# A change to a kernel

A Trainium2 kernel in raw Bass. Each change is traced through the code before it is run; then its result is given, and at the end why.

## The inputs

From the reference program:

~~~python
kernel_name = 'mk_seq_postln_d1_jaxref_r2_486bb3'
~~~

The reference program's inputs, by name, type and shape:

~~~text
L0_attn_x: float32 [8, 1024, 512]
L0_attn_W_in: float32 [512, 2048]
L0_attn_b_in: float32 [2048]
L0_attn_conv_w: float32 [1024, 1, 4]
L0_attn_conv_b: float32 [1024]
L0_attn_A: float32 [1024, 16]
L0_attn_C: float32 [1024, 16]
L0_attn_Dp: float32 [1024]
L0_attn_W_out: float32 [1024, 512]
L0_attn_b_out: float32 [512]
L0_ffn_ln_gamma: float32 [512]
L0_ffn_ln_beta: float32 [512]
L0_ffn_fc1_q: int32 [512, 2048]
L0_ffn_fc1_scales: float32 [4, 2048]
L0_ffn_fc1_bias: float32 [2048]
L0_ffn_fc2_q: int32 [2048, 512]
L0_ffn_fc2_scales: float32 [16, 512]
L0_ffn_fc2_bias: float32 [512]
~~~

## The kernel

This version passes the check below. Parts that the changes do not touch are left out, as marked.

~~~python
from contextlib import ExitStack
import concourse.bass as bass
from concourse import mybir
F32 = mybir.dt.float32
F16 = mybir.dt.float16
I32 = mybir.dt.int32
ALU = mybir.AluOpType
ACT = mybir.ActivationFunctionType
P = 128
B, L, D = 8, 1024, 512
E, NS, KC = 1024, 16, 4
F, G = 2048, 128
T = 64
TOK = B * T
CHUNKS = L // T
TT = TOK // P
KD, KE, KF = D // P, E // P, F // P
PAD = KC - 1
W_SCALE = 64.0
C_SCALE = 16.0
GATE_SCALE = 2.0 * C_SCALE
EPS = 1e-5
COL_BIN = 0
COL_CW = COL_BIN + 2 * KE
COL_CB = COL_CW + KE * KC
COL_DP = COL_CB + KE
COL_GAM = COL_DP + KE
COL_BET = COL_GAM + KD
# ... lines 29 to 31 left out
NPAR = COL_S2 + KF * KD
LAG = 2
STEPS = KF + LAG
ACT_K = KF // 2
SEL_W = 2 * P - NS
STEP_U = 6
STEP_SEL = 8
STEP_CHAIN = 9
CHAIN_PER = 6
STEP_R2 = 0
STEP_OUT = 5
STEP_X1B = 11
STEP_XB = 16
STEP_PREP = 15
R_LOOP = (4, CHUNKS - 1)
def chain_in_a(s):
    if s < STEP_CHAIN:
        return 0, 0
    return (s - STEP_CHAIN) * CHAIN_PER, (s - STEP_CHAIN + 1) * CHAIN_PER
CHAIN_B = (STEPS - STEP_CHAIN) * CHAIN_PER
def on_dve(k, m):
    return m < 2 or (m == 2 and k >= ACT_K)
def n_zdve(k, m):
    return 2 * k + max(0, k - ACT_K) + m + 1
def n_zact(k, m):
    return 2 * k + (m - 2) + 1 if k < ACT_K else 2 * ACT_K + (k - ACT_K) + 1
def n_zadd(k, m):
    return n_zact(k, m) - 2
N_ZDVE, N_ZACT, N_ZADD = n_zdve(KF - 1, 2), n_zact(KF - 1, 3), n_zadd(KF - 1, 3)
def seq_block_kernel(nc, xT_d, x_d, win_d, wout_d, q1_d, q2_d, par_d, bout_d, b2_d, a_d, ct_d,
                     selu_d, selh_d, ident_d, out_d):
    ctx = ExitStack()
    with ctx:
        def sb(name, shape, dt):
            return ctx.enter_context(nc.sbuf_tensor(name, shape, dt))
        def sem(name):
            return ctx.enter_context(nc.semaphore(name))
        win = sb("win", [P, 2, KD, 2 * E], F16)
        wout = sb("wout", [P, 2, KE, D], F16)
        q1 = sb("q1", [P, KD, F], F16)
        q2 = sb("q2", [P, KF, D], F16)
# ... lines 73 to 80 left out
        bout = sb("bout", [P, D], F32)
        b2h = sb("b2h", [P, D], F32)
        neg_half = sb("neg_half", [P, TT], F32)
        xT_raw = sb("xT_raw", [P, KD, TOK], F32)
        xT = sb("xT", [P, 2, KD, TOK], F16)
        xp = sb("xp", [P, KE, B, PAD + T], F32)
        xc = sb("xc", [P, KE, B, T], F32)
        conv_acc = sb("conv_acc", [P, 2, B, T], F32)
        u_part = conv_acc[:, 0, :, :].rearrange("p b t -> p (b t)")
        u_sb = sb("u_sb", [P, T], F32)
        h_sb = sb("h_sb", [P, 1 + T], F32)
        h_hi = sb("h_hi", [P, T], F16)
# ... lines 93 to 111 left out
        acc_bank = [ctx.enter_context(nc.psum_tensor(f"acc{n}", [P, 512], F32)) for n in range(4)]
        work = [ctx.enter_context(nc.psum_tensor(f"work{n}", [P, 512], F32)) for n in range(4)]
        FC1_BANK, FC2_BANK, MISC, ZBANK = (0, 1, 2, 0), (1, 2, 0, 1), 2, 3
        s_par = sem("params_loaded")
        s_const = sem("consts_loaded")
        s_stage = [sem(f"stage_loaded{n}") for n in range(2)]
        s_wconv_hi = sem("weights_hi_part")
        s_wconv = sem("weights_converted")
        s_wq = sem("ffn_converted")
        s_setup = sem("setup_done")
        s_pool0 = sem("pool_setup")
        s_ct = sem("ct_step")
        s_xraw = sem("xT_loaded")
        s_xhi = sem("xT_hi")
        s_xlo = sem("xT_lo_dve")
        s_xlo2 = sem("xT_lo_pool")
        s_xres_in = sem("x_loaded")
        s_xb = sem("x_plus_bias")
        s_xp_ps = sem("xp_psum")
        s_xp = sem("xp_ready")
        s_conv = sem("conv_step")
# ... lines 133 to 135 left out
        s_U_ps = sem("u_psum")
# ... lines 137 to 142 left out
        s_z_ps = sem("z_psum")
# ... lines 144 to 178 left out
        stage = [x1b[:, :, :].rearrange("p a b -> p (a b)"), ffn_tmp[:, :, :].rearrange("p a b -> p (a b)")]
        ct_raw = zT[0:3 * NS, 0:2, :].rearrange("p a b -> p (a b)")
        def wait(eng, s, chunk, per, n):
            v = chunk * per + n
            if isinstance(v, int) and v <= 0:
                return
            eng.wait_ge(s, v)
        def col(c):
            return par[:, c:c + 1]
        def heads(ap):
            return ap.rearrange("p (b t) -> p b t", b=B)
        def prep_m(r):
            return 2 * r if not isinstance(r, int) or r < CHUNKS else 2 * r - 1
        def prep_f(r):
            return 2 * r - 1 if not isinstance(r, int) or r > 0 else 0
        class Round:
            def __init__(self, r):
                known = isinstance(r, int)
                self.r, self.f, self.m, self.b, self.d = r, r, r - 1, r - 2, r - 3
                self.has_f, self.has_m, self.has_b, self.has_d = (
                    not known or 0 <= r - n < CHUNKS for n in range(4))
                self.has_next = not known or r + 1 < CHUNKS
        def rounds(eng, body):
            for r in range(R_LOOP[0]):
                body(Round(r))
            with eng.Fori(*R_LOOP) as r:
                body(Round(r))
            for r in range(R_LOOP[1], CHUNKS + 3):
                body(Round(r))
        PIECES = [("win_x", 0), ("win_x", 1), ("win_z", 0), ("win_z", 1), ("wout", 0), ("wout", 1)] \
            + [("q1", g) for g in range(4)] + [("q2", g) for g in range(4)]
        N_FLOAT = 6
        def stage_src(kind, n):
            if kind == "win_x":
                return win_d[:, 2 * n:2 * n + 2, 0:E]
# ... lines 214 to 220 left out
        block = ctx.enter_context(nc.Block())
        @block.sync
        def _(sp):
            def load_xT(c):
                sp.dma_start(xT_raw[:, :, :], xT_d[c]).then_inc(s_xraw, 16)
            def load_piece(n):
                kind, k = PIECES[n]
                if n >= N_FLOAT + 2:
                    sp.wait_ge(s_wq, n - 2 - N_FLOAT + 1)
                elif n >= 2:
                    sp.wait_ge(s_wconv, n - 2 + 1)
                dst = stage[n % 2]
                if n >= N_FLOAT:
                    dst = dst.bitcast(I32)
                src = stage_src(kind, k)
                if kind != "q1":
                    dst = dst.rearrange("p (a b) -> p a b", a=src.shape[1])
                sp.dma_start(dst, src).then_inc(s_stage[n % 2], 16)
            def raw_used(q):
                wait(sp, s_xhi, q, 4, 4)
                wait(sp, s_xlo, q, 2, 2)
                wait(sp, s_xlo2, q, 2, 2)
            sp.dma_start(par[:, :], par_d).then_inc(s_par, 16)
            load_piece(0)
            load_xT(0)
            load_piece(1)
            for dst, src in ((a_sb[:, :, :], a_d), (selu[:, :], selu_d), (selh[:, :, :, :], selh_d),
                             (ct_raw, ct_d), (ident[:, :], ident_d), (bout[:, :], bout_d), (b2h[:, :], b2_d)):
                sp.dma_start(dst, src).then_inc(s_const, 16)
            for n in range(2, N_FLOAT):
                load_piece(n)
            def body(R):
                if R.has_m:
                    raw_used(prep_f(R.r) if R.has_f else prep_m(R.r - 1))
                    load_xT(R.m)
                if R.has_next:
                    raw_used(prep_m(R.r) if R.has_m else prep_f(R.r))
                    load_xT(R.r + 1)
                if not R.has_m and R.has_f:
                    for n in range(N_FLOAT, len(PIECES)):
                        load_piece(n)
                if R.has_d:
                    wait(sp, s_on, R.d, 4, 4)
                    sp.dma_start(out_d[R.d], x1b[:, :, :]).then_inc(s_out, 16)
                if R.has_m:
                    wait(sp, s_x1b, R.b, 4, 4)
                    sp.dma_start(xr[:, :, :], x_d[R.m]).then_inc(s_xres_in, 16)
            rounds(sp, body)
            sp.wait_ge(s_out, 16 * CHUNKS)
        @block.scalar
        def _(act):
            def x_hi(q, k):
                if k == 0:
                    wait(act, s_xraw, q, 16, 16)
                nc.scalar.activation(xT[:, 0, k, :], xT_raw[:, k, :], ACT.Copy).then_inc(s_xhi, 1)
            def xp_evac(c, e):
                wait(act, s_xp_ps, c, 8, e + 1)
                wait(act, s_xc, c - 1, 8, e + 1)
                nc.scalar.activation(xp[:, e, :, PAD:PAD + T], heads(work[(ZBANK, 0)[e % 2]][:, :]), ACT.Identity,
                                     bias=col(COL_BIN + e), scale=1.0 / W_SCALE).then_inc(s_xp, 1)
            def xc_copy(c, e):
                wait(act, s_conv, c, 5 * KE, 10 * (e // 2) + 9 + e % 2)
                wait(act, s_v, c - 1, 8, e + 1)
                nc.scalar.activation(xc[:, e, :, :], xp[:, e, :, PAD:PAD + T], ACT.Copy).then_inc(s_xc, 1)
            def ln_apply(c, n, t, dst, src, done):
                wait(act, s_nm[n], c, 1, 1)
                nc.scalar.activation(dst[:, t, :], src[:, t, :], ACT.Identity, bias=nmr[:, n, t:t + 1],
                                     scale=rstd[:, n, t:t + 1]).then_inc(done, 1)
# ... lines 289 to 347 left out
            def h3_evac(c):
                wait(act, s_h_ps, c, 1, 1)
                wait(act, s_c_ps, c - 1, 8, 8)
                nc.scalar.activation(h3[:, :], work[MISC][0:3 * NS, :], ACT.Copy).then_inc(s_h3, 1)
            def gate_tanh(c, e):
                wait(act, s_z_ps, c, 8, e + 1)
                wait(act, s_y, c, 8, e)
                nc.scalar.activation(gth[:, :], work[ZBANK][:, :], ACT.Tanh,
                                     bias=bz_half[:, e:e + 1], scale=0.5 / W_SCALE).then_inc(s_th, 1)
            def body(R):
                if R.has_m:
                    for t in range(CHAIN_B, T):
                        h_step(R.m, t)
                for e in range(KE):
                    if R.has_f:
                        xp_evac(R.f, e)
                    if R.has_b and e == 1:
                        for t in range(TT):
                            ln_apply(R.b, 0, t, xr, xr, s_x1)
                    if R.has_b and e == 4:
                        for t in range(TT):
                            if t == 0:
                                wait(act, s_flo, R.d, KF, KF)
                            ln_apply(R.b, 1, t, nrm, xr, s_n)
                    if R.has_m and e == 4:
                        h3_evac(R.m)
                    if R.has_b and e == 5:
                        for k in range(KD):
                            nT_evac(R.b, k)
                if R.has_m:
                    if R.has_f:
                        wait(act, s_xp_ps, R.f, 8, 8)
                    else:
                        wait(act, s_z_ps, R.m - 1, 8, 8)
                    for k in range(KD):
                        x_hi(prep_m(R.r), k)
                for s in range(STEPS):
                    if R.has_b and s < KF:
                        fc1_first(R.b, s)
                    if R.has_f and s == STEP_U + 1:
                        u_part_evac(R.f)
                    if R.has_f and s == STEP_SEL + 1:
                        carry(R.f)
                        u_evac(R.f)
                    a, z = chain_in_a(s) if R.has_f else (0, 0)
                    if R.has_b and 1 <= s <= KF:
                        silu(R.b, s - 1)
                    for t in range(a, z):
                        h_step(R.f, t)
                    if R.has_b and s >= LAG:
                        for m in range(2, KD):
                            if not on_dve(s - LAG, m):
                                fc2_read(R.b, s - LAG, m)
                    if R.has_m and (s == 0 or (s % 2 == 1 and s < 2 * KE - 1)):
                        gate_tanh(R.m, (s + 1) // 2)
                    if R.has_f and s % 2 == 0 and 2 <= s:
                        xc_copy(R.f, s // 2 - 1)
                    if R.has_d and s == STEP_OUT:
                        for t in range(TT):
                            ln_apply(R.d, 2, t, x1b, x1b, s_on)
                    if R.has_next and s == STEP_PREP:
                        if R.has_m:
                            wait(act, s_z_ps, R.m, 8, 8)
                        else:
                            wait(act, s_xp_ps, R.f, 8, 8)
                        for k in range(KD):
                            x_hi(prep_f(R.r + 1), k)
            nc.scalar.preload_act_table_set("silu_and_others")
            for k in range(KD):
                x_hi(0, k)
            act.wait_ge(s_par, 16)
            act.wait_ge(s_setup, 4)
            rounds(act, body)
        @block.vector
        def _(dve):
            def setup():
                dve.wait_ge(s_par, 16)
                nc.vector.tensor_scalar(bz_half[:, :], par[:, COL_BIN + KE:COL_BIN + 2 * KE], 0.5, None,
                                        ALU.mult).then_inc(s_setup, 1)
                nc.vector.memset(xp[:, :, :, 0:PAD], 0.0).then_inc(s_setup, 1)
                nc.vector.memset(h_sb[:, T:T + 1], 0.0).then_inc(s_setup, 1)
                nc.vector.tensor_scalar(dp_sc[:, :], par[:, COL_DP:COL_DP + KE], C_SCALE, None,
                                        ALU.mult).then_inc(s_setup, 1)
            def setup_ct():
                dve.wait_ge(s_const, 16 * 7)
                nc.vector.tensor_scalar(ct3[:, :], ct_raw, C_SCALE, None, ALU.mult).then_inc(s_ct, 1)
                dve.wait_ge(s_ct, 1)
                lo = slice(2 * NS, 3 * NS)
                nc.vector.scalar_tensor_tensor(ct3[lo, :], ct_raw[lo, :], C_SCALE, ct3[lo, :],
                                               ALU.mult, ALU.subtract).then_inc(s_ct, 1)
            def split_piece(n):
                kind, k = PIECES[n]
                dve.wait_ge(s_stage[n % 2], 16 * (n // 2 + 1))
                if kind == "wout":
                    hi, lo = (wout[:, q, 4 * k:4 * k + 4, :] for q in range(2))
                    raw = stage[n % 2].rearrange("p (a b) -> p a b", a=4)
                else:
                    at = 0 if kind == "win_x" else E
                    hi, lo = (win[:, q, 2 * k:2 * k + 2, at:at + E] for q in range(2))
                    raw = stage[n % 2].rearrange("p (a b) -> p a b", a=2)
                nc.vector.tensor_scalar(hi, raw, W_SCALE, None, ALU.mult).then_inc(s_wconv_hi, 1)
                dve.wait_ge(s_wconv_hi, n + 1)
                nc.vector.scalar_tensor_tensor(lo, raw, W_SCALE, hi, ALU.mult, ALU.subtract)\
                    .then_inc(s_wconv, 1)
            def x_lo(q, k):
                wait(dve, s_xhi, q, 4, k + 1)
                nc.vector.tensor_tensor(xT[:, 1, k, :], xT_raw[:, k, :], xT[:, 0, k, :], ALU.subtract)\
                    .then_inc(s_xlo, 1)
            def conv_step(c, pair, j):
                per, at = 5 * KE, 10 * pair
                for i in range(2):
                    e = 2 * pair + i
                    x, acc = xp[:, e], conv_acc[:, i]
                    if j == 0:
                        wait(dve, s_xp, c, 8, e + 1)
                        if pair > 0:
                            wait(dve, s_conv, c, per, at - 1 + i)
                        else:
                            wait(dve, s_U_ps, c - 1, 1, 1)
                        nc.vector.tensor_scalar(acc, x[:, :, 0:T], col(COL_CW + KC * e), col(COL_CB + e),
                                                ALU.mult, ALU.add).then_inc(s_conv, 1)
                        continue
                    wait(dve, s_conv, c, per, at + 2 * j - 1 + i)
                    if j < KC - 1:
                        nc.vector.scalar_tensor_tensor(acc, x[:, :, j:j + T], col(COL_CW + KC * e + j), acc,
                                                       ALU.mult, ALU.add).then_inc(s_conv, 1)
                    elif j == KC - 1:
                        nc.vector.tensor_copy(x[:, :, 0:PAD], x[:, :, T:T + PAD]).then_inc(s_conv, 1)
                    else:
                        nc.vector.scalar_tensor_tensor(x[:, :, PAD:PAD + T], x[:, :, PAD:PAD + T],
                                                       col(COL_CW + KC * e + PAD), acc,
                                                       ALU.mult, ALU.add).then_inc(s_conv, 1)
            def ln_stats(c, n, src, src_sem, t):
                wait(dve, src_sem, c, 4, t + 1)
                nc.vector.bn_stats(stats[:, n, t, :], src[:, t, :]).then_inc(s_st[n], 1)
            def ln_finish(c, n):
                for t in range(TT):
                    dve.wait_ge(s_setup, 4)
                    wait(dve, s_st[n], c, 4, t + 1)
                    nc.vector.bn_aggr(mv[:, n, t, :], stats[:, n, t, :]).then_inc(s_mv[n], 1)
                wait(dve, s_mv[n], c, 4, 4)
                nc.vector.tensor_scalar(veps[:, n, :], mv[:, n, :, 1], EPS, None, ALU.add).then_inc(s_ve[n], 1)
            def ln_shift(c, n):
                wait(dve, s_rs[n], c, 1, 1)
                nc.vector.scalar_tensor_tensor(nmr[:, n, :], mv[:, n, :, 0], -1.0, rstd[:, n, :],
                                               ALU.mult, ALU.mult).then_inc(s_nm[n], 1)
# ... lines 494 to 498 left out
            def residual2(c, t):
                wait(dve, s_zt_ps, c, 4, t + 1)
                wait(dve, s_x1b, c, 4, t + 1)
                nc.vector.scalar_tensor_tensor(x1b[:, t, :], acc_bank[t][:, :], 0.5,
                                               x1b[:, t, :], ALU.mult, ALU.add).then_inc(s_r2, 1)
            def nT_lo(c, k):
                wait(dve, s_nt, c, 4, k + 1)
                nc.vector.tensor_tensor(nT[:, 1, k, :], tmp[:, k % 2, :], nT[:, 0, k, :], ALU.subtract)\
                    .then_inc(s_nlo, 1)
# ... lines 508 to 531 left out
            def h_parts(c):
                wait(dve, s_h, c, T + 1, T + 1)
                wait(dve, s_h_ps, c - 1, 1, 1)
                nc.vector.tensor_copy(h_hi[:, :], h_sb[:, 1:T + 1]).then_inc(s_hhi, 1)
                wait(dve, s_hhi, c, 1, 1)
                nc.vector.tensor_tensor(h_lo[:, :], h_sb[:, 1:T + 1], h_hi[:, :], ALU.subtract).then_inc(s_hlo, 1)
# ... lines 538 to 544 left out
            def gate(c, e):
# ... lines 546 to 554 left out
                else:
                    wait(dve, s_ok, c - 1, KE - 1, KE - 2 + e)
                nc.vector.tensor_copy(y_ring[:, e % 3, 0, :], gy[:, :]).then_inc(s_yhi, 1)
            def body(R):
                if R.has_b:
                    for t in range(TT):
                        residual(R.b, t)
                        ln_stats(R.b, 0, xr, s_r, t)
                    ln_finish(R.b, 0)
                if R.has_m:
                    h_parts(R.m)
                if R.has_b:
                    ln_shift(R.b, 0)
                if R.has_f:
                    for j in range(5):
                        conv_step(R.f, 0, j)
                if R.has_b:
                    for t in range(TT):
                        ln_stats(R.b, 1, xr, s_x1, t)
                    ln_finish(R.b, 1)
                    ln_shift(R.b, 1)
                if R.has_f:
                    for j in range(5):
                        conv_step(R.f, 1, j)
                if R.has_b:
                    for k in range(KD):
                        nT_lo(R.b, k)
                if R.has_m:
                    for k in (0, 2):
                        x_lo(prep_m(R.r), k)
                for s in range(STEPS):
                    if R.has_m and (s == 1 or (s % 2 == 0 and 2 <= s < 2 * KE)):
                        gate_v(R.m, s // 2)
                    if R.has_b and s < KF:
                        fc1_groups(R.b, s)
                    if R.has_f and s < 5:
                        conv_step(R.f, 2 + 2 * s // 5, 2 * s % 5)
                    if R.has_b and s >= LAG:
                        for m in range(3):
                            if on_dve(s - LAG, m):
                                fc2_add(R.b, s - LAG, m)
                    if R.has_m and (s == 1 or (s % 2 == 0 and 2 <= s < 2 * KE)):
                        gate(R.m, s // 2)
                    if R.has_f and s < 5:
                        conv_step(R.f, 2 + (2 * s + 1) // 5, (2 * s + 1) % 5)
                    if R.has_d and STEP_R2 <= s < STEP_R2 + TT:
                        residual2(R.d, s - STEP_R2)
                        ln_stats(R.d, 2, x1b, s_r2, s - STEP_R2)
                        if s == STEP_R2 + TT - 1:
                            ln_finish(R.d, 2)
                    if R.has_d and s == STEP_R2 + TT:
                        ln_shift(R.d, 2)
                    if R.has_next and s == STEP_PREP + 1:
                        for k in (0, 2):
                            x_lo(prep_f(R.r + 1), k)
            setup()
            for n in range(2):
                split_piece(n)
            for k in (0, 2):
                x_lo(0, k)
            for n in range(2, N_FLOAT):
                split_piece(n)
            setup_ct()
            rounds(dve, body)
        @block.gpsimd
        def _(pool):
            def x_lo(q, k):
                wait(pool, s_xhi, q, 4, k + 1)
                nc.gpsimd.tensor_tensor(xT[:, 1, k, :], xT_raw[:, k, :], xT[:, 0, k, :], ALU.subtract)\
                    .then_inc(s_xlo2, 1)
            def x_bias(c, t):
                wait(pool, s_xres_in, c, 16, 16)
                nc.gpsimd.tensor_tensor(xr[:, t, :], xr[:, t, :], bout[:, :], ALU.add).then_inc(s_xb, 1)
            def ln_rstd(c, n):
                wait(pool, s_ve[n], c, 1, 1)
                nc.gpsimd.tensor_tensor(rstd[:, n, :], veps[:, n, :], neg_half[:, :], ALU.pow)\
                    .then_inc(s_rs[n], 1)
            def x1_bias(c, t):
                wait(pool, s_x1, c, 4, t + 1)
                wait(pool, s_out, c - 1, 16, 16)
                nc.gpsimd.tensor_tensor(x1b[:, t, :], xr[:, t, :], b2h[:, :], ALU.add).then_inc(s_x1b, 1)
            def silu_lo(c, s):
                wait(pool, s_fhi, c, KF, s + 1)
                nc.gpsimd.tensor_tensor(f_ring[:, s % 3, 1, :], fs[:, s % 2, :], f_ring[:, s % 3, 0, :],
                                        ALU.subtract).then_inc(s_flo, 1)
            def fc2_add(c, k, m):
                wait(pool, s_za, c, N_ZACT, n_zact(k, m))
                if k >= 2:
                    wait(pool, s_zp, c, N_ZADD, n_zadd(k - 1, m))
                nc.gpsimd.tensor_tensor(zT[:, m, :], zT[:, m, :], tmp[:, m - 2, :], ALU.add).then_inc(s_zp, 1)
            def y_lo(c, e):
                wait(pool, s_yhi, c, 8, e + 1)
                nc.gpsimd.tensor_tensor(y_ring[:, e % 3, 1, :], gy[:, :], y_ring[:, e % 3, 0, :],
                                        ALU.subtract).then_inc(s_ylo, 1)
            def body(R):
                if R.has_b:
                    ln_rstd(R.b, 0)
                    ln_rstd(R.b, 1)
                if R.has_m:
                    for k in (1, 3):
                        x_lo(prep_m(R.r), k)
                if R.has_f and not R.has_m:
                    for n in range(N_FLOAT, len(PIECES)):
                        kind, g = PIECES[n]
                        pool.wait_ge(s_stage[n % 2], 16 * (n // 2 + 1))
                        raw = stage[n % 2].bitcast(I32)
                        dst = q1[:, g, :]
                        if kind == "q2":
                            raw, dst = raw.rearrange("p (a b) -> p a b", a=4), q2[:, 4 * g:4 * g + 4, :]
                        nc.gpsimd.tensor_scalar(dst, raw, -128.0, 1.0, ALU.add, ALU.mult).then_inc(s_wq, 1)
                for s in range(STEPS):
                    if R.has_b and 1 <= s <= KF:
                        silu_lo(R.b, s - 1)
                    if R.has_m and (s == 1 or (s % 2 == 0 and 2 <= s < 2 * KE)):
                        y_lo(R.m, s // 2)
                    if R.has_b and s > LAG:
                        for m in range(2, KD):
                            if not on_dve(s - LAG, m):
                                fc2_add(R.b, s - LAG, m)
                    if R.has_d and s == STEP_R2 + TT - 1:
                        ln_rstd(R.d, 2)
                    if R.has_b and STEP_X1B <= s < STEP_X1B + TT:
                        x1_bias(R.b, s - STEP_X1B)
                    if R.has_m and s >= STEP_XB:
                        for t in (2 * (s - STEP_XB), 2 * (s - STEP_XB) + 1):
                            x_bias(R.m, t)
                    if R.has_next and s == STEP_PREP + 1:
                        for k in (1, 3):
                            x_lo(prep_f(R.r + 1), k)
            nc.gpsimd.memset(neg_half[:, :], -0.5).then_inc(s_pool0, 1)
            for k in (1, 3):
                x_lo(0, k)
            pool.wait_ge(s_const, 16 * 7)
            nc.gpsimd.tensor_scalar(b2h[:, :], b2h[:, :], 0.5, 0.0, ALU.mult, ALU.add).then_inc(s_pool0, 1)
            pool.wait_ge(s_pool0, 2)
            rounds(pool, body)
        @block.tensor
        def _(pe):
            def three(out, lhs_hi, lhs_lo, rhs_hi, rhs_lo, start, stop):
                nc.tensor.matmul(out, lhs_hi, rhs_hi, start=start, stop=False)
                nc.tensor.matmul(out, lhs_hi, rhs_lo, start=False, stop=False)
                return nc.tensor.matmul(out, lhs_lo, rhs_hi, start=False, stop=stop)
            def xT_ready(q, k):
                wait(pe, s_xhi, q, 4, k + 1)
                if k % 2 == 0:
                    wait(pe, s_xlo, q, 2, k // 2 + 1)
                else:
                    wait(pe, s_xlo2, q, 2, k // 2 + 1)
            def in_proj(out, e, k):
                w = slice(e * P, (e + 1) * P)
                return three(out, win[:, 0, k, w], win[:, 1, k, w], xT[:, 0, k, :], xT[:, 1, k, :],
                             k == 0, k == KD - 1)
            def x_proj(R, e):
                if e >= 2:
                    wait(pe, s_xp, R.f, 8, e - 1)
                elif e == 0:
                    wait(pe, s_th, R.b, 8, 8)
                elif R.has_d:
                    wait(pe, s_zd, R.d, N_ZDVE, N_ZDVE)
                for k in range(KD):
                    if e == 0:
                        xT_ready(prep_f(R.r), k)
                    mm = in_proj(work[(ZBANK, 0)[e % 2]][:, :], e, k)
                mm.then_inc(s_xp_ps, 1)
            def turn_back(R, t):
                wait(pe, s_zd, R.d, N_ZDVE, N_ZDVE)
                wait(pe, s_zp, R.d, N_ZADD, N_ZADD)
                if R.has_b:
                    wait(pe, s_r, R.b, 4, t + 1)
                else:
                    wait(pe, s_r2, R.d - 1, 4, 4)
                for k in range(KD):
                    mm = nc.tensor.transpose(acc_bank[t][:, k * P:(k + 1) * P], zT[:, k, t * P:(t + 1) * P],
                                             ident[:, :])
                mm.then_inc(s_zt_ps, 1)
            def norm_T(R, k):
                if k == 0:
                    wait(pe, s_n, R.b, 4, 4)
                    if R.has_d:
                        wait(pe, s_za, R.d, N_ZACT, N_ZACT)
                elif k == 1:
                    if R.has_m:
                        wait(pe, s_h3, R.m, 1, 1)
                    else:
                        wait(pe, s_v, R.b, 8, 8)
                        wait(pe, s_zd, R.d, N_ZDVE, N_ZDVE)
                else:
                    wait(pe, s_nt, R.b, 4, k - 1)
                for t in range(TT):
                    mm = nc.tensor.transpose(work[1 + k % 2][:, t * P:(t + 1) * P], nrm[:, t, k * P:(k + 1) * P],
                                             ident[:, :])
                mm.then_inc(s_nt_ps, 1)
# ... lines 747 to 836 left out
            def h_select(R):
# ... lines 838 to 843 left out
                for b in range(B):
# ... lines 845 to 847 left out
                    mm = nc.tensor.matmul(o, selh[:, 1, b, :], h_lo[:, :], start=False, stop=b == B - 1,
                                          skip_group_check=True)
                mm.then_inc(s_h_ps, 1)
            def z_proj(R, e, k):
                if k == 0:
# ... lines 853 to 855 left out
                        wait(pe, s_xp, R.f, 8, 7)
                    else:
                        wait(pe, s_th, R.b, 8, 8)
                if e == 0:
                    xT_ready(prep_m(R.r), k)
                mm = in_proj(work[ZBANK][:, :], KE + e, k)
                if k == KD - 1:
                    mm.then_inc(s_z_ps, 1)
            def ch_proj(R, e):
                if e == 0:
# ... lines 866 to 874 left out
            def out_proj(R, k, t):
# ... lines 876 to 887 left out
                if k == KE - 1:
                    mm.then_inc(s_o_ps, 1)
                elif t == TT - 1:
                    mm.then_inc(s_ok, 1)
            def body(R):
                for e in range(KE):
                    if R.has_f:
                        x_proj(R, e)
                    if R.has_m and e == 3:
                        h_select(R)
                    if R.has_b and e == 5:
                        for k in range(KD):
                            norm_T(R, k)
                    if R.has_d and e == 6:
                        for t in range(TT):
                            turn_back(R, t)
                for i in range(2):
                    products(R, 0, i)
                if R.has_m:
                    for k in range(KD):
                        z_proj(R, 0, k)
                    ch_proj(R, 0)
                for e in range(1, KE + 1):
                    for i in range(4):
                        if R.has_m and e < KE:
                            z_proj(R, e, i)
                        products(R, 2 * e - 1, i)
                    if R.has_m and e < KE:
                        ch_proj(R, e)
                    for i in range(4):
                        if R.has_m and e >= 2:
                            out_proj(R, e - 2, i)
                        products(R, 2 * e, i)
                    if R.has_f and 2 * e == STEP_U:
                        u_proj(R)
                    if R.has_f and 2 * e == STEP_SEL:
                        u_select(R)
                for i in range(4):
                    if R.has_m:
                        out_proj(R, KE - 1, i)
                    products(R, STEPS - 1, i)
            pe.wait_ge(s_wconv, 2)
            pe.wait_ge(s_const, 16 * 7)
            body(Round(0))
            pe.wait_ge(s_wconv, N_FLOAT)
            pe.wait_ge(s_ct, 2)
            pe.wait_ge(s_wq, len(PIECES) - N_FLOAT)
            for r in range(1, R_LOOP[0]):
                body(Round(r))
            with pe.Fori(*R_LOOP) as r:
                body(Round(r))
            for r in range(R_LOOP[1], CHUNKS + 3):
                body(Round(r))
def kernel(**inputs):
# ... lines 942 to 951 left out
    A = v["L0_attn_A"]
# ... lines 953 to 985 left out
    for name, a in arrays.items():
        a = np.ascontiguousarray(a)
        feed[f"{name}_dram"] = a
        args.append(nc.dram_tensor(f"{name}_dram", a.shape, mybir.dt.from_np(a.dtype), kind="ExternalInput").ap())
    args.append(nc.dram_tensor("out_dram", (CHUNKS, P, TT, D), F32, kind="ExternalOutput").ap())
# ... lines 991 to 995 left out
~~~

## The check

Each version is built for the chip and then run in the instruction-level simulator with its race detector on. The run must end, and the outputs must be finite and agree with the reference within bounds. A version can fail by a data race, a semaphore race, a deadlock, NaN or inf, wrong values, a read of memory that it has not written, or a refusal by the build. The simulator fills memory that was never written with NaN and refuses most reads of bytes that still belong to an earlier tile. The race detector takes semaphore waits and drains, with what follows from them, as order. Queue order serves between TensorE's matmuls and transposes, except in the row-tile case below; on another engine it does not order a compute instruction's write after an earlier compute instruction's read, whatever the distance. It also counts as data races, when nothing orders them, two engines on one PSUM bank and 32-partition quadrant, reads included; two matmuls from different row tiles of one tiling mode into one bank and quadrant; and two Pool instructions in which different Q7 cores both read or both write the same 16 partitions, the cores being counted from each operand's start partition. A wait on an engine's compute instruction covers its earlier compute instructions. Most reads of SBUF or PSUM bytes last written under another tensor's name are refused, padding included.

## Change 1, to the kernel above

~~~diff
--- before.py
+++ after.py
@@ -34,21 +34,27 @@
 STEPS = KF + LAG
 ACT_K = KF // 2
 SEL_W = 2 * P - NS
-STEP_U = 6
-STEP_SEL = 8
-STEP_CHAIN = 9
-CHAIN_PER = 6
+CONV_B = 13
+CONV_A = {0: 2, 1: 1, 3: 1, 5: 2, 7: 1}
+STEP_U = 8
+STEP_SEL = 10
+STEP_CHAIN = 11
+CHAIN_PER = 8
 STEP_R2 = 0
 STEP_OUT = 5
-STEP_X1B = 11
-STEP_XB = 16
-STEP_PREP = 15
-R_LOOP = (4, CHUNKS - 1)
+STEP_X1B = 7
+STEP_XB = 13
+STEP_PREP = 14
+STEP_PREP2 = 16
+R_LOOP = (4, CHUNKS - 2)
 def chain_in_a(s):
     if s < STEP_CHAIN:
         return 0, 0
-    return (s - STEP_CHAIN) * CHAIN_PER, (s - STEP_CHAIN + 1) * CHAIN_PER
-CHAIN_B = (STEPS - STEP_CHAIN) * CHAIN_PER
+    return min(T, (s - STEP_CHAIN) * CHAIN_PER), min(T, (s - STEP_CHAIN + 1) * CHAIN_PER)
+CHAIN_B = min(T, (STEPS - STEP_CHAIN) * CHAIN_PER)
+def conv_in_a(s):
+    a = CONV_B + sum(CONV_A.get(q, 0) for q in range(s))
+    return [divmod(n, 5) for n in range(a, a + CONV_A.get(s, 0))]
 def on_dve(k, m):
     return m < 2 or (m == 2 and k >= ACT_K)
 def n_zdve(k, m):
@@ -81,11 +87,11 @@
         bout = sb("bout", [P, D], F32)
         b2h = sb("b2h", [P, D], F32)
         neg_half = sb("neg_half", [P, TT], F32)
-        xT_raw = sb("xT_raw", [P, KD, TOK], F32)
-        xT = sb("xT", [P, 2, KD, TOK], F16)
+        xT_ring = sb("xT_ring", [P, 2, 2, KD, TOK], F16)
         xp = sb("xp", [P, KE, B, PAD + T], F32)
         xc = sb("xc", [P, KE, B, T], F32)
         conv_acc = sb("conv_acc", [P, 2, B, T], F32)
+        xT_raw = conv_acc[:, :, :, :].rearrange("p a b t -> p a (b t)")
         u_part = conv_acc[:, 0, :, :].rearrange("p b t -> p (b t)")
         u_sb = sb("u_sb", [P, T], F32)
         h_sb = sb("h_sb", [P, 1 + T], F32)
@@ -123,8 +129,7 @@
         s_ct = sem("ct_step")
         s_xraw = sem("xT_loaded")
         s_xhi = sem("xT_hi")
-        s_xlo = sem("xT_lo_dve")
-        s_xlo2 = sem("xT_lo_pool")
+        s_xlo = sem("xT_lo")
         s_xres_in = sem("x_loaded")
         s_xb = sem("x_plus_bias")
         s_xp_ps = sem("xp_psum")
@@ -187,13 +192,12 @@
             return par[:, c:c + 1]
         def heads(ap):
             return ap.rearrange("p (b t) -> p b t", b=B)
-        def prep_m(r):
-            return 2 * r if not isinstance(r, int) or r < CHUNKS else 2 * r - 1
-        def prep_f(r):
-            return 2 * r - 1 if not isinstance(r, int) or r > 0 else 0
         class Round:
-            def __init__(self, r):
+            def __init__(self, r, odd=None):
                 known = isinstance(r, int)
+                odd = r % 2 if known else odd
+                self.first, self.second = known and r == 0, known and r == 1
+                self.slot_f, self.slot_m = odd, 1 - odd
                 self.r, self.f, self.m, self.b, self.d = r, r, r - 1, r - 2, r - 3
                 self.has_f, self.has_m, self.has_b, self.has_d = (
                     not known or 0 <= r - n < CHUNKS for n in range(4))
@@ -201,8 +205,9 @@
         def rounds(eng, body):
             for r in range(R_LOOP[0]):
                 body(Round(r))
-            with eng.Fori(*R_LOOP) as r:
-                body(Round(r))
+            with eng.Fori(*R_LOOP, 2) as r:
+                body(Round(r, 0))
+                body(Round(r + 1, 1))
             for r in range(R_LOOP[1], CHUNKS + 3):
                 body(Round(r))
         PIECES = [("win_x", 0), ("win_x", 1), ("win_z", 0), ("win_z", 1), ("wout", 0), ("wout", 1)] \
@@ -221,8 +226,13 @@
         block = ctx.enter_context(nc.Block())
         @block.sync
         def _(sp):
-            def load_xT(c):
-                sp.dma_start(xT_raw[:, :, :], xT_d[c]).then_inc(s_xraw, 16)
+            def load_xT(c, half):
+                if half == 0:
+                    wait(sp, s_U_ps, c - 1, 1, 1)
+                else:
+                    wait(sp, s_xhi, c, 4, 2)
+                    wait(sp, s_xlo, c, 4, 2)
+                sp.dma_start(xT_raw, xT_d[c][:, 2 * half:2 * half + 2, :]).then_inc(s_xraw, 16)
             def load_piece(n):
                 kind, k = PIECES[n]
                 if n >= N_FLOAT + 2:
@@ -236,43 +246,40 @@
                 if kind != "q1":
                     dst = dst.rearrange("p (a b) -> p a b", a=src.shape[1])
                 sp.dma_start(dst, src).then_inc(s_stage[n % 2], 16)
-            def raw_used(q):
-                wait(sp, s_xhi, q, 4, 4)
-                wait(sp, s_xlo, q, 2, 2)
-                wait(sp, s_xlo2, q, 2, 2)
             sp.dma_start(par[:, :], par_d).then_inc(s_par, 16)
+            load_xT(0, 0)
             load_piece(0)
-            load_xT(0)
+            load_xT(0, 1)
             load_piece(1)
             for dst, src in ((a_sb[:, :, :], a_d), (selu[:, :], selu_d), (selh[:, :, :, :], selh_d),
                              (ct_raw, ct_d), (ident[:, :], ident_d), (bout[:, :], bout_d), (b2h[:, :], b2_d)):
                 sp.dma_start(dst, src).then_inc(s_const, 16)
-            for n in range(2, N_FLOAT):
-                load_piece(n)
             def body(R):
-                if R.has_m:
-                    raw_used(prep_f(R.r) if R.has_f else prep_m(R.r - 1))
-                    load_xT(R.m)
-                if R.has_next:
-                    raw_used(prep_m(R.r) if R.has_m else prep_f(R.r))
-                    load_xT(R.r + 1)
-                if not R.has_m and R.has_f:
+                if R.first:
+                    for n in range(2, N_FLOAT):
+                        load_piece(n)
+                if R.second:
                     for n in range(N_FLOAT, len(PIECES)):
                         load_piece(n)
                 if R.has_d:
                     wait(sp, s_on, R.d, 4, 4)
                     sp.dma_start(out_d[R.d], x1b[:, :, :]).then_inc(s_out, 16)
+                if R.has_next:
+                    load_xT(R.r + 1, 0)
                 if R.has_m:
                     wait(sp, s_x1b, R.b, 4, 4)
                     sp.dma_start(xr[:, :, :], x_d[R.m]).then_inc(s_xres_in, 16)
+                if R.has_next:
+                    load_xT(R.r + 1, 1)
             rounds(sp, body)
             sp.wait_ge(s_out, 16 * CHUNKS)
         @block.scalar
         def _(act):
-            def x_hi(q, k):
-                if k == 0:
-                    wait(act, s_xraw, q, 16, 16)
-                nc.scalar.activation(xT[:, 0, k, :], xT_raw[:, k, :], ACT.Copy).then_inc(s_xhi, 1)
+            def x_hi(c, slot, k):
+                if k % 2 == 0:
+                    wait(act, s_xraw, c, 32, 16 * (k // 2 + 1))
+                    wait(act, s_z_ps, c - 2, 8, 8)
+                nc.scalar.activation(xT_ring[:, slot, 0, k, :], xT_raw[:, k % 2, :], ACT.Copy).then_inc(s_xhi, 1)
             def xp_evac(c, e):
                 wait(act, s_xp_ps, c, 8, e + 1)
                 wait(act, s_xc, c - 1, 8, e + 1)
@@ -361,26 +368,19 @@
                 for e in range(KE):
                     if R.has_f:
                         xp_evac(R.f, e)
-                    if R.has_b and e == 1:
+                    if R.has_b and e == 2:
                         for t in range(TT):
                             ln_apply(R.b, 0, t, xr, xr, s_x1)
-                    if R.has_b and e == 4:
+                    if R.has_m and e == 3:
+                        h3_evac(R.m)
+                    if R.has_b and e == 5:
                         for t in range(TT):
                             if t == 0:
                                 wait(act, s_flo, R.d, KF, KF)
                             ln_apply(R.b, 1, t, nrm, xr, s_n)
-                    if R.has_m and e == 4:
-                        h3_evac(R.m)
-                    if R.has_b and e == 5:
-                        for k in range(KD):
+                    if R.has_b and e in (5, 6):
+                        for k in (2 * (e - 5), 2 * (e - 5) + 1):
                             nT_evac(R.b, k)
-                if R.has_m:
-                    if R.has_f:
-                        wait(act, s_xp_ps, R.f, 8, 8)
-                    else:
-                        wait(act, s_z_ps, R.m - 1, 8, 8)
-                    for k in range(KD):
-                        x_hi(prep_m(R.r), k)
                 for s in range(STEPS):
                     if R.has_b and s < KF:
                         fc1_first(R.b, s)
@@ -405,16 +405,13 @@
                     if R.has_d and s == STEP_OUT:
                         for t in range(TT):
                             ln_apply(R.d, 2, t, x1b, x1b, s_on)
-                    if R.has_next and s == STEP_PREP:
-                        if R.has_m:
-                            wait(act, s_z_ps, R.m, 8, 8)
-                        else:
-                            wait(act, s_xp_ps, R.f, 8, 8)
-                        for k in range(KD):
-                            x_hi(prep_f(R.r + 1), k)
+                    for half in range(2):
+                        if R.has_next and s == (STEP_PREP, STEP_PREP2)[half]:
+                            for k in (2 * half, 2 * half + 1):
+                                x_hi(R.r + 1, R.slot_m, k)
             nc.scalar.preload_act_table_set("silu_and_others")
             for k in range(KD):
-                x_hi(0, k)
+                x_hi(0, 0, k)
             act.wait_ge(s_par, 16)
             act.wait_ge(s_setup, 4)
             rounds(act, body)
@@ -449,10 +446,6 @@
                 dve.wait_ge(s_wconv_hi, n + 1)
                 nc.vector.scalar_tensor_tensor(lo, raw, W_SCALE, hi, ALU.mult, ALU.subtract)\
                     .then_inc(s_wconv, 1)
-            def x_lo(q, k):
-                wait(dve, s_xhi, q, 4, k + 1)
-                nc.vector.tensor_tensor(xT[:, 1, k, :], xT_raw[:, k, :], xT[:, 0, k, :], ALU.subtract)\
-                    .then_inc(s_xlo, 1)
             def conv_step(c, pair, j):
                 per, at = 5 * KE, 10 * pair
                 for i in range(2):
@@ -463,7 +456,8 @@
                         if pair > 0:
                             wait(dve, s_conv, c, per, at - 1 + i)
                         else:
-                            wait(dve, s_U_ps, c - 1, 1, 1)
+                            wait(dve, s_xhi, c, 4, 4)
+                            wait(dve, s_xlo, c, 4, 4)
                         nc.vector.tensor_scalar(acc, x[:, :, 0:T], col(COL_CW + KC * e), col(COL_CB + e),
                                                 ALU.mult, ALU.add).then_inc(s_conv, 1)
                         continue
@@ -555,6 +549,10 @@
                 else:
                     wait(dve, s_ok, c - 1, KE - 1, KE - 2 + e)
                 nc.vector.tensor_copy(y_ring[:, e % 3, 0, :], gy[:, :]).then_inc(s_yhi, 1)
+            def conv_b(R, a, z):
+                if R.has_f:
+                    for n in range(a, z):
+                        conv_step(R.f, *divmod(n, 5))
             def body(R):
                 if R.has_b:
                     for t in range(TT):
@@ -565,38 +563,37 @@
                     h_parts(R.m)
                 if R.has_b:
                     ln_shift(R.b, 0)
-                if R.has_f:
-                    for j in range(5):
-                        conv_step(R.f, 0, j)
+                conv_b(R, 0, 2)
                 if R.has_b:
                     for t in range(TT):
                         ln_stats(R.b, 1, xr, s_x1, t)
                     ln_finish(R.b, 1)
+                conv_b(R, 2, 3)
+                if R.has_b:
                     ln_shift(R.b, 1)
-                if R.has_f:
-                    for j in range(5):
-                        conv_step(R.f, 1, j)
+                conv_b(R, 3, 8)
                 if R.has_b:
-                    for k in range(KD):
+                    for k in range(2):
                         nT_lo(R.b, k)
-                if R.has_m:
-                    for k in (0, 2):
-                        x_lo(prep_m(R.r), k)
+                conv_b(R, 8, 10)
+                if R.has_b:
+                    for k in range(2, KD):
+                        nT_lo(R.b, k)
+                conv_b(R, 10, CONV_B)
                 for s in range(STEPS):
                     if R.has_m and (s == 1 or (s % 2 == 0 and 2 <= s < 2 * KE)):
                         gate_v(R.m, s // 2)
                     if R.has_b and s < KF:
                         fc1_groups(R.b, s)
-                    if R.has_f and s < 5:
-                        conv_step(R.f, 2 + 2 * s // 5, 2 * s % 5)
                     if R.has_b and s >= LAG:
                         for m in range(3):
                             if on_dve(s - LAG, m):
                                 fc2_add(R.b, s - LAG, m)
                     if R.has_m and (s == 1 or (s % 2 == 0 and 2 <= s < 2 * KE)):
                         gate(R.m, s // 2)
-                    if R.has_f and s < 5:
-                        conv_step(R.f, 2 + (2 * s + 1) // 5, (2 * s + 1) % 5)
+                    if R.has_f:
+                        for pair, j in conv_in_a(s):
+                            conv_step(R.f, pair, j)
                     if R.has_d and STEP_R2 <= s < STEP_R2 + TT:
                         residual2(R.d, s - STEP_R2)
                         ln_stats(R.d, 2, x1b, s_r2, s - STEP_R2)
@@ -604,24 +601,20 @@
                             ln_finish(R.d, 2)
                     if R.has_d and s == STEP_R2 + TT:
                         ln_shift(R.d, 2)
-                    if R.has_next and s == STEP_PREP + 1:
-                        for k in (0, 2):
-                            x_lo(prep_f(R.r + 1), k)
+                if R.first:
+                    for n in range(2, N_FLOAT):
+                        split_piece(n)
+                    setup_ct()
             setup()
             for n in range(2):
                 split_piece(n)
-            for k in (0, 2):
-                x_lo(0, k)
-            for n in range(2, N_FLOAT):
-                split_piece(n)
-            setup_ct()
             rounds(dve, body)
         @block.gpsimd
         def _(pool):
-            def x_lo(q, k):
-                wait(pool, s_xhi, q, 4, k + 1)
-                nc.gpsimd.tensor_tensor(xT[:, 1, k, :], xT_raw[:, k, :], xT[:, 0, k, :], ALU.subtract)\
-                    .then_inc(s_xlo2, 1)
+            def x_lo(c, slot, k):
+                wait(pool, s_xhi, c, 4, k + 1)
+                nc.gpsimd.tensor_tensor(xT_ring[:, slot, 1, k, :], xT_raw[:, k % 2, :], xT_ring[:, slot, 0, k, :],
+                                        ALU.subtract).then_inc(s_xlo, 1)
             def x_bias(c, t):
                 wait(pool, s_xres_in, c, 16, 16)
                 nc.gpsimd.tensor_tensor(xr[:, t, :], xr[:, t, :], bout[:, :], ALU.add).then_inc(s_xb, 1)
@@ -646,23 +639,21 @@
                 wait(pool, s_yhi, c, 8, e + 1)
                 nc.gpsimd.tensor_tensor(y_ring[:, e % 3, 1, :], gy[:, :], y_ring[:, e % 3, 0, :],
                                         ALU.subtract).then_inc(s_ylo, 1)
+            def ffn_weights(n):
+                kind, g = PIECES[n]
+                pool.wait_ge(s_stage[n % 2], 16 * (n // 2 + 1))
+                raw = stage[n % 2].bitcast(I32)
+                dst = q1[:, g, :]
+                if kind == "q2":
+                    raw, dst = raw.rearrange("p (a b) -> p a b", a=4), q2[:, 4 * g:4 * g + 4, :]
+                nc.gpsimd.tensor_scalar(dst, raw, -128.0, 1.0, ALU.add, ALU.mult).then_inc(s_wq, 1)
             def body(R):
                 if R.has_b:
                     ln_rstd(R.b, 0)
                     ln_rstd(R.b, 1)
-                if R.has_m:
-                    for k in (1, 3):
-                        x_lo(prep_m(R.r), k)
-                if R.has_f and not R.has_m:
-                    for n in range(N_FLOAT, len(PIECES)):
-                        kind, g = PIECES[n]
-                        pool.wait_ge(s_stage[n % 2], 16 * (n // 2 + 1))
-                        raw = stage[n % 2].bitcast(I32)
-                        dst = q1[:, g, :]
-                        if kind == "q2":
-                            raw, dst = raw.rearrange("p (a b) -> p a b", a=4), q2[:, 4 * g:4 * g + 4, :]
-                        nc.gpsimd.tensor_scalar(dst, raw, -128.0, 1.0, ALU.add, ALU.mult).then_inc(s_wq, 1)
                 for s in range(STEPS):
+                    if R.second and s < len(PIECES) - N_FLOAT:
+                        ffn_weights(N_FLOAT + s)
                     if R.has_b and 1 <= s <= KF:
                         silu_lo(R.b, s - 1)
                     if R.has_m and (s == 1 or (s % 2 == 0 and 2 <= s < 2 * KE)):
@@ -675,15 +666,15 @@
                         ln_rstd(R.d, 2)
                     if R.has_b and STEP_X1B <= s < STEP_X1B + TT:
                         x1_bias(R.b, s - STEP_X1B)
-                    if R.has_m and s >= STEP_XB:
-                        for t in (2 * (s - STEP_XB), 2 * (s - STEP_XB) + 1):
-                            x_bias(R.m, t)
-                    if R.has_next and s == STEP_PREP + 1:
-                        for k in (1, 3):
-                            x_lo(prep_f(R.r + 1), k)
+                    if R.has_m and STEP_XB <= s < STEP_XB + TT:
+                        x_bias(R.m, s - STEP_XB)
+                    for half in range(2):
+                        if R.has_next and s == (STEP_PREP, STEP_PREP2)[half]:
+                            for k in (2 * half, 2 * half + 1):
+                                x_lo(R.r + 1, R.slot_m, k)
             nc.gpsimd.memset(neg_half[:, :], -0.5).then_inc(s_pool0, 1)
-            for k in (1, 3):
-                x_lo(0, k)
+            for k in range(KD):
+                x_lo(0, 0, k)
             pool.wait_ge(s_const, 16 * 7)
             nc.gpsimd.tensor_scalar(b2h[:, :], b2h[:, :], 0.5, 0.0, ALU.mult, ALU.add).then_inc(s_pool0, 1)
             pool.wait_ge(s_pool0, 2)
@@ -694,16 +685,10 @@
                 nc.tensor.matmul(out, lhs_hi, rhs_hi, start=start, stop=False)
                 nc.tensor.matmul(out, lhs_hi, rhs_lo, start=False, stop=False)
                 return nc.tensor.matmul(out, lhs_lo, rhs_hi, start=False, stop=stop)
-            def xT_ready(q, k):
-                wait(pe, s_xhi, q, 4, k + 1)
-                if k % 2 == 0:
-                    wait(pe, s_xlo, q, 2, k // 2 + 1)
-                else:
-                    wait(pe, s_xlo2, q, 2, k // 2 + 1)
-            def in_proj(out, e, k):
+            def in_proj(out, slot, e, k):
                 w = slice(e * P, (e + 1) * P)
-                return three(out, win[:, 0, k, w], win[:, 1, k, w], xT[:, 0, k, :], xT[:, 1, k, :],
-                             k == 0, k == KD - 1)
+                return three(out, win[:, 0, k, w], win[:, 1, k, w], xT_ring[:, slot, 0, k, :],
+                             xT_ring[:, slot, 1, k, :], k == 0, k == KD - 1)
             def x_proj(R, e):
                 if e >= 2:
                     wait(pe, s_xp, R.f, 8, e - 1)
@@ -713,8 +698,9 @@
                     wait(pe, s_zd, R.d, N_ZDVE, N_ZDVE)
                 for k in range(KD):
                     if e == 0:
-                        xT_ready(prep_f(R.r), k)
-                    mm = in_proj(work[(ZBANK, 0)[e % 2]][:, :], e, k)
+                        wait(pe, s_xhi, R.f, 4, k + 1)
+                        wait(pe, s_xlo, R.f, 4, k + 1)
+                    mm = in_proj(work[(ZBANK, 0)[e % 2]][:, :], R.slot_f, e, k)
                 mm.then_inc(s_xp_ps, 1)
             def turn_back(R, t):
                 wait(pe, s_zd, R.d, N_ZDVE, N_ZDVE)
@@ -856,9 +842,7 @@
                         wait(pe, s_xp, R.f, 8, 7)
                     else:
                         wait(pe, s_th, R.b, 8, 8)
-                if e == 0:
-                    xT_ready(prep_m(R.r), k)
-                mm = in_proj(work[ZBANK][:, :], KE + e, k)
+                mm = in_proj(work[ZBANK][:, :], R.slot_m, KE + e, k)
                 if k == KD - 1:
                     mm.then_inc(s_z_ps, 1)
             def ch_proj(R, e):
@@ -895,12 +879,12 @@
                         x_proj(R, e)
                     if R.has_m and e == 3:
                         h_select(R)
-                    if R.has_b and e == 5:
-                        for k in range(KD):
-                            norm_T(R, k)
-                    if R.has_d and e == 6:
+                    if R.has_d and e == 5:
                         for t in range(TT):
                             turn_back(R, t)
+                    if R.has_b and e in (5, 6):
+                        for k in (2 * (e - 5), 2 * (e - 5) + 1):
+                            norm_T(R, k)
                 for i in range(2):
                     products(R, 0, i)
                 if R.has_m:
@@ -934,8 +918,9 @@
             pe.wait_ge(s_wq, len(PIECES) - N_FLOAT)
             for r in range(1, R_LOOP[0]):
                 body(Round(r))
-            with pe.Fori(*R_LOOP) as r:
-                body(Round(r))
+            with pe.Fori(*R_LOOP, 2) as r:
+                body(Round(r, 0))
+                body(Round(r + 1, 1))
             for r in range(R_LOOP[1], CHUNKS + 3):
                 body(Round(r))
 def kernel(**inputs):
~~~

### Trace

1. The diff in order:
- Constants: `CONV_B = 13`, `CONV_A`; U, SEL and CHAIN steps move to 8, 10, 11; 8 chain steps per slot; new X1B, XB, PREP, PREP2; loop (4, 14); `conv_in_a`.
- Buffers: `xT` becomes `xT_ring` with two slots; `xT_raw` becomes a view of `conv_acc`, half a chunk at a time.
- Semaphores: `s_xlo2` goes, `s_xlo` counts 4 per chunk.
- `Round` gains `first`, `second`, `slot_f`, `slot_m`; `Fori` steps by 2 with two bodies.
- SP: `load_xT(c, half)`; float pieces 2 to 5 move into round 0 and ffn pieces 6 to 13 into round 1.
- ScalarE: `x_hi` takes a slot; LayerNorm and `h3_evac` positions move; x_hi moves to steps 14 and 16.
- VectorE: `x_lo` removed; conv placement changed; `split_piece(2..5)` and `setup_ct` move to the end of round 0.
- Pool: does all `x_lo`; `ffn_weights` moves to steps 0 to 7 of round 1; `x_bias` at 13 to 16.
- TensorE: slot arguments; `turn_back` at e == 5, `norm_T` split over e 5 and 6; `Fori` step. Its waits around `body(Round(0))` are context lines.

2. Constants. STEPS = 18. `chain_in_a` covers s = 11..17, so t = 0..55, and CHAIN_B = min(64, 56) = 56; the next round does 56..63. All 64 are covered once. `CONV_A` sums to 7, and 13 + 7 = 20 = 4 pairs x 5; s = 0 gives n = 13, 14, and s = 7 gives n = 19. Conv ends at s = 7, before STEP_U = 8. Loop trips r = 4, 6, 8, 10, 12 cover rounds 4..13, and `range(14, 19)` does the rest.

3. Does each slot match its chunk? At r = 4, `slot_f` = 0 and `slot_m` = 1; chunk 5 is written to `slot_m` = 1, and round 5 reads it as `slot_f` = 1. Chunk 4 is then read in round 5 as `slot_m` = 0. In the last prep, r = 14 writes chunk 15 to slot 1. Overwriting chunk c - 2 needs z_proj done: `wait(act, s_z_ps, c - 2, 8, 8)`. Pool's low halves wait `s_xhi`, which comes after that wait. This holds.

4. Prologue. SP issues `load_xT(0, 0)` with no effective wait (0). ScalarE waits `s_xraw` 16, makes k = 0, 1, and `s_xhi` = 2. Pool's `x_lo(0, 0, k)` brings `s_xlo` to 2. `load_xT(0, 1)` waits for both at 2, so every reader of the raw half is finished before it is replaced. The second DMA takes `s_xraw` to 32 only after the first reached 16, so no increments mix. VectorE's first conv write waits for `s_xhi` 4 and `s_xlo` 4. The alias has one tensor name, `conv_acc`, so no foreign-name read arises.

5. Can `load_xT(1, 0)` hit live `conv_acc` bytes? It waits `s_U_ps` 1. The u_proj and u_select waits are left out. The old `conv_step` relied on this same semaphore for rewriting `conv_acc`, but the DMA now also depends on it for the second half. u_proj must follow the whole conv to be correct, since u_part_evac overwrites `conv_acc[:, 0]`; the printed lines alone cannot settle its exact wait. No finding is drawn from it.

6. Round 0 with the moved splits. SP: `load_piece(2)` waits `s_wconv` 1 and `load_piece(3)` waits 2, both met by VectorE before its rounds. `load_piece(4)` waits `s_wconv` 3, from `split_piece(2)` at the end of VectorE's round 0. VectorE's round 0 needs the conv inputs: `s_xp` from ScalarE's xp_evac, fed by TensorE's `body(Round(0))`, which stands behind waits for `s_wconv` 2 and `s_const` 112. The constants are issued before SP's rounds. So VectorE reaches the splits, `s_wconv` gets to 6, and `setup_ct` takes `s_ct` to 2. ScalarE's step 14 waits for chunk 1's raw load, which SP issues after piece 5. No cycle in round 0.

7. TensorE after round 0 executes `pe.wait_ge(s_wconv, N_FLOAT)` (6, met), `pe.wait_ge(s_ct, 2)` (met), then `pe.wait_ge(s_wq, len(PIECES) - N_FLOAT)`, which is 14 - 6 = 8. Only after that does `body(Round(1))` begin. Who brings `s_wq` to 8? Only `ffn_weights`, one increment each. The old Pool body ran all eight in round 0 (`R.has_f and not R.has_m`), with no wait on TensorE's round 1 among them. The new one runs under `if R.second and s < len(PIECES) - N_FLOAT`.

8. Pool in round 1 by hand (f = 1, m = 0, no b, no d):
- s = 0: `ffn_weights(6)`. SP's `load_piece(6)` waits `s_wconv` 5, met. `s_wq` = 1.
- s = 1: `ffn_weights(7)`; `load_piece(7)` waits `s_wconv` 6, met. `s_wq` = 2.
- s = 1, next: `R.has_m and (s == 1 ...)` is true, so `y_lo(0, 0)` executes `wait(pool, s_yhi, 0, 8, 1)`, a wait for `s_yhi` >= 1.
Pool's stream is stopped there until VectorE's `gate(0, 0)` has run. `ffn_weights(8)` comes only at s = 2.

9. Can `s_yhi` reach 1 without TensorE's round 1? Its increment is `tensor_copy(y_ring...).then_inc(s_yhi, 1)` in `gate`, called only with `R.has_m`, so first in VectorE's round 1 at s = 1. Before its step loop VectorE runs `conv_b(R, 0, 2)`, whose `conv_step(1, 0, 0)` executes `wait(dve, s_xp, c, 8, e + 1)` = 9. `s_xp` comes only from `xp_evac`; chunk 0 gives 8. The ninth is `xp_evac(1, 0)`, which waits `s_xp_ps` 9, incremented by `x_proj` inside TensorE's `body(Round(1))`. The hidden part of `gate` is not needed: VectorE is already stopped ahead of it.

10. The cycle is closed: TensorE waits `s_wq` 8 with the value at 2; Pool waits `s_yhi` 1; VectorE waits `s_xp` 9; ScalarE waits `s_xp_ps` 9; that increment belongs to TensorE's round 1. SP could load piece 8 (needs `s_wq` 1) and piece 9 (needs 2), then blocks on piece 10 (needs 3). No other engine increments `s_wq`. Timing does not matter.

11. Remaining places, briefly. In steady rounds, SP loads half 0 after u_select (TensorE step 10), x at `s_x1b` from Pool steps 7..10, and half 1 after step 14 prep on ScalarE and Pool; consumers at 14, 13..16 and 16 follow these, so no further cycle is seen. The new Pool operands are all SBUF, legal for that engine. `norm_T` and `turn_back` reordering depends partly on omitted waits, and those rounds (2 and later) are never reached.

12. Weighing: nothing printed gives a race or a bad value in round 0; the one doubt is the hidden u_proj wait in step 5. The circular wait at the start of round 1 is certain on every schedule and needs no unseen line. The forecast is a hang, with TensorE held at `s_wq` >= 8.

Verdict before the run: it deadlocks (chance of passing: 2 in 100).

### Result

The version deadlocked.

~~~text
DeadlockException: Deadlock detected!
simulate(): machine quiescent with 17 timeline(s) still parked — deadlock:
  core 0 I-10165: parked on SemWait { wait: SyncWait { sync_type: semaphore, id: 133, ant_name: Some("y_hi"), wait_mode: sem_ge_imm, wait_value: Some(1), wait_reg: None }, receive_overhead_ns: 35 }
  core 0 I-11805: parked on SemWait { wait: SyncWait { sync_type: semaphore, id: 106, ant_name: Some("ffn_converted"), wait_mode: sem_ge_imm, wait_value: Some(8), wait_reg: None }, receive_overhead_ns: 12 }
  core 0 I-410: parked on SemWait { wait: SyncWait { sync_type: semaphore, id: 115, ant_name: Some("xp_psum"), wait_mode: sem_ge_imm, wait_value: Some(9), wait_reg: None }, receive_overhead_ns: 4 }
[cut]
~~~

## Trying a fix

Steps 7 to 10 found it: `ffn_converted` 8 is TensorE, `y_hi` 1 Pool and `xp_psum` 9 ScalarE; the listing is cut. The repair must let TensorE run round 1 before waiting for `s_wq`. Waiting ahead of round 2 also keeps `ffn_weights` in Pool's steps.

~~~diff
--- before.py
+++ after.py
@@ -916,6 +916,7 @@
             pe.wait_ge(s_wconv, N_FLOAT)
             pe.wait_ge(s_ct, 2)
+            body(Round(1))
             pe.wait_ge(s_wq, len(PIECES) - N_FLOAT)
-            for r in range(1, R_LOOP[0]):
+            for r in range(2, R_LOOP[0]):
                 body(Round(r))
             with pe.Fori(*R_LOOP, 2) as r:
~~~

Round 1 of TensorE now feeds `xp_evac(1, 0)`, so VectorE and Pool pass their steps and `s_wq` reaches 8. The FFN first runs in round 2, when `has_b` holds; that the left-out `products` uses the weights only there is likely. Writes over the staging bytes in round 2 appear to follow TensorE's wait. The main risk is a second fault in the reordered rounds, which were never reached. Chance of passing: 80 in 100.

The patched version passed the check.

The pass confirms that the cycle is gone and that no second fault shows in this check; the patched version was not run on a chip. The patch cures the fault, adds no order and gives up no part of the change. "The repair must let TensorE run round 1 before waiting" is false: Pool could instead make all eight `ffn_weights` calls before its first `y_lo` of round 1, at the price of their spread over steps 0 to 7. Two points of the try rest on left-out lines: that `products` uses the FFN weights only with `has_b`, and that the writes over the staging bytes in round 2 follow TensorE's wait. The pass agrees with both, but the printed lines do not show them.

## Why change 1 failed

A wait for a count is safe only if its producer can reach the full count without work that stands behind that wait. In the passing kernel Pool converted all eight pieces in round 0, before it needed anything from TensorE's round 1. The rule comes from the code's own waits. The Trainium skill lists an unsatisfiable set of semaphore waits as a cause of hangs, so a chip would hang too (not run).

The trace in hindsight. The forecast was right, and by the real cause; steps 7 to 10 decided it and hold. The reached count of 2 is not shown in the message and follows from the code. Step 9 passes over `h_parts(0)`, which VectorE runs before `conv_b` and which waits for `s_h` 65; ScalarE being parked at `xp_psum` 9, after its chain steps in the code, agrees with that wait not being the block. The doubt in step 5 about `u_proj`, whose waits are left out, is not settled by the deadlock, but the patched version keeps those lines and passed the detector. Step 11 also leaned on omitted waits, and the same pass covers it in the simulator only.

To carry over. When work that feeds a counted semaphore is moved to a later round or interleaved with other steps, recheck every unchanged wait on that semaphore: walk the producer's queue up to the full count and confirm that no wait on the way needs work that stands behind the consumer's wait.
